# A change to a kernel

A Trainium2 kernel in Tile for eight cores. Each change is traced through the code before it is run; then its result is given, and at the end why.

## The inputs

From the reference program:

~~~python
kernel_name = 'mk_conv_preact_d1_conv_nchw256_20b66c'
_drawn_inputs = setup_float32
def setup_float32(seed: int = 0):
    np.random.seed(seed)
    _w = jnp.asarray
    def _rec_inputs():
        import jax
        import jax.numpy as jnp
        _gk = jax.random.key(0)
        x = -2.928e-05 + 0.1 * jax.random.normal(jax.random.fold_in(_gk, 1), (4, 256, 64, 64), jnp.float32)
        return x
    x = _rec_inputs()
    def _L0_conv_setup():
        import jax, jax.numpy as jnp
        import numpy as np
        B, C, H, W = (4, 256, 64, 64)
        CI = C // 2
        EPS = 1e-05
        key = jax.random.key(0)
        ks = jax.random.split(key, 3)
        return {'x': jax.random.normal(ks[0], (B, C, H, W), dtype=jnp.float32) * 0.1, 'g_w': jax.random.normal(ks[1], (CI, C), dtype=jnp.float32) * 0.05, 'g_b': jnp.zeros((CI,), dtype=jnp.float32), 'W_w': jax.random.normal(ks[2], (C, CI), dtype=jnp.float32) * 0.05, 'W_b': jnp.zeros((C,), dtype=jnp.float32), 'gamma': jnp.ones((C,), dtype=jnp.float32), 'beta': jnp.zeros((C,), dtype=jnp.float32)}
    _L0_conv_all = _L0_conv_setup()
    _L0_conv_in = {k: v for k, v in _L0_conv_all.items() if k in ('g_w', 'g_b', 'W_w', 'W_b', 'gamma', 'beta', )}
    del _L0_conv_all
    return {
        "x": x,
        "L0_conv_g_w": _L0_conv_in["g_w"],
        "L0_conv_g_b": _L0_conv_in["g_b"],
        "L0_conv_W_w": _L0_conv_in["W_w"],
        "L0_conv_W_b": _L0_conv_in["W_b"],
        "L0_conv_gamma": _L0_conv_in["gamma"],
        "L0_conv_beta": _L0_conv_in["beta"],
    }
def setup_float32(seed=0):
    import zlib
    import numpy as np
    out = dict(_drawn_inputs(seed))
    spreads = {'L0_conv_g_b': (0.0, 0.1),
     'L0_conv_W_b': (0.0, 0.1),
     'L0_conv_gamma': (1.0, 0.2),
     'L0_conv_beta': (0.0, 0.1)}
    factors = {}
    for name, (base, spread) in spreads.items():
        noise = np.random.default_rng([zlib.crc32(name.encode()), seed]).standard_normal(out[name].shape)
        drawn = base * np.exp(spread * noise) if base else spread * noise
        out[name] = jnp.asarray(drawn.astype(out[name].dtype))
    for name, factor in factors.items():
        out[name] = (out[name] * factor).astype(out[name].dtype)
    return out
def setup_inputs():
    return {k: jnp.asarray(v).astype(jnp.bfloat16) for k, v in setup_float32(0).items()}
~~~

## The kernel

This version passes the check below.

~~~python
import numpy as np
import concourse.bass as bass
from concourse import mybir
from concourse.libnrt import get_dma_mask_from_physical, logical_to_physical_core_id, PhysicalAddress
F32 = mybir.dt.float32
BF = mybir.dt.bfloat16
AF = mybir.ActivationFunctionType
ALU = mybir.AluOpType
AX = mybir.AxisListType
PS = bass.MemoryType.PSUM
POOL = mybir.EngineType.Pool
NP = 4096
NTOT = 4 * NP
S_SH, T_SH, N_MID = 46.0, -34.0, 256.0
DIRECT = {0: [0, 1, 4, 5], 1: [1, 4, 5], 2: [2, 3, 6, 7], 3: [3, 6, 7], 4: [6, 7], 5: [6, 7], 6: [], 7: []}
def input_shard_spec():
    return {}
def kernel(tc, ins, outs):
    nc = tc.nc
    x, out = ins["x"], outs[0]
    xv = x.rearrange("b (h p) y w -> p b h (y w)", p=128)
    ov = out.rearrange("b (h p) y w -> p b h (y w)", p=128)
    with tc.tile_pool(name="keep", bufs=1) as kp, tc.tile_pool(name="wk", bufs=2) as wk, \
            tc.tile_pool(name="sm", bufs=4) as sm, \
            tc.tile_pool(name="pf", bufs=2, space=PS) as pf, \
            tc.tile_pool(name="pa", bufs=4, space=PS) as pa:
        def ftile():
            return pf.tile([128, 1024], F32, name="f", tag="f")
        def atile():
            return pa.tile([128, 512], F32, name="acc", tag="acc")
        pid = nc.partition_id()
        batch = pid // 2
        half = pid % 2
        nhalf = (pid + 1) % 2
        offs = [half * 2048, half * 2048 + 1024, nhalf * 1024 + 1024, nhalf * 3072]
        xs = kp.tile([128, 2, NP], BF, name="xs")
        for g in range(4):
            for k in range(2 if g == 3 else 1):
                w = 512 if g == 3 else 1024
                nc.sync.dma_start(out=xs[:, :, g * 1024 + k * 512:g * 1024 + k * 512 + w],
                                  in_=xv[:, bass.ds(batch, 1), :, bass.ds(offs[g] + k * 512, w)])
        gwr = kp.tile([128, 256], BF, name="gwr")
        nc.sync.dma_start(out=gwr[:], in_=ins["L0_conv_g_w"][:, :])
        wwr = kp.tile([128, 2, 128], BF, name="wwr")
        nc.sync.dma_start(out=wwr[:], in_=ins["L0_conv_W_w"].rearrange("(h p) c -> p h c", p=128))
        gb2 = kp.tile([128, 2, 2], BF, name="gb2")
        nc.sync.dma_start(out=gb2[:, 0, :], in_=ins["L0_conv_gamma"].rearrange("(h p) -> p h", p=128))
        nc.sync.dma_start(out=gb2[:, 1, :], in_=ins["L0_conv_beta"].rearrange("(h p) -> p h", p=128))
        xr = kp.tile([128, 3, 2, NP], BF, name="xr")
        for b in range(2):
            for h in range(2):
                nc.sync.dma_start(out=xr[:, b, h, :], in_=xv[:, b + 1, h, :])
        cs = kp.tile([128, 2, 128], F32, name="cs")
        nc.gpsimd.memset(cs[:, 0], 0.125)
        nc.gpsimd.memset(cs[:, 1], 1.0)
        cgv = cs[:, 0].rearrange("p (j i) -> p j i", i=8)
        nc.gpsimd.affine_select(cgv, cgv, pattern=[[-8, 16], [0, 8]], compare_op=ALU.is_ge, fill=0.0, base=0, channel_multiplier=1)
        nc.gpsimd.affine_select(cgv, cgv, pattern=[[8, 16], [0, 8]], compare_op=ALU.is_ge, fill=0.0, base=7, channel_multiplier=-1)
        cg = kp.tile([128, 128], BF, name="cg")
        nc.gpsimd.tensor_copy(cg[:], cs[:, 0])
        nc.gpsimd.affine_select(cs[:, 1], cs[:, 1], pattern=[[-1, 128]], compare_op=ALU.is_equal, fill=0.0, base=0, channel_multiplier=1)
        idb = kp.tile([128, 128], BF, name="idb")
        nc.gpsimd.tensor_copy(idb[:], cs[:, 1])
        mhalf = kp.tile([128, 128], BF, name="mhalf")
        nc.gpsimd.memset(mhalf[:], -0.5)
        eps = kp.tile([128, 1], F32, name="eps")
        nc.vector.memset(eps[:], 1e-5)
        oneb = kp.tile([128, 1], BF, name="oneb")
        nc.vector.memset(oneb[:], 1.0)
        mh = kp.tile([128, 2], F32, name="mh")
        nc.vector.memset(mh[:], -0.5)
        wbias = kp.tile([128, 1], F32, name="wbias")
        nc.vector.memset(wbias[:], T_SH - N_MID / 2)
        st = kp.tile([128, 8, 6], F32, name="st")
        sa = kp.tile([128, 5], F32, name="sa")
        p1s = atile()
        for g in range(4):
            sl = slice(g * 1024, (g + 1) * 1024)
            for k in range(2):
                nc.vector.bn_stats(st[:, g * 2 + k, :], xs[:, 0, g * 1024 + k * 512:g * 1024 + (k + 1) * 512])
            for k in range(2 if g == 3 else 1):
                w = 512 if g == 3 else 1024
                junk = wk.tile([128, 1024], BF, name="junk", bufs=2)
                nc.scalar.activation(junk[:, :w], xs[:, 1, g * 1024 + k * 512:g * 1024 + k * 512 + w], AF.Square, accum_out=sa[:, g + k:g + k + 1])
            for k in range(2):
                nc.tensor.matmul(p1s[:], cg[:], xs[:, 1, g * 1024 + k * 512:g * 1024 + (k + 1) * 512],
                                 start=(g == 0 and k == 0), stop=(g == 3 and k == 1))
        s1 = kp.tile([128, 1], F32, name="s1")
        junk = wk.tile([128, 1024], BF, name="junk", bufs=2)
        nc.scalar.activation(junk[:, 0:512], p1s[:], AF.Identity, accum_out=s1[:])
        mv = kp.tile([128, 2, 2], F32, name="mv")
        nc.vector.tensor_reduce(mv[:, 1, 1:2], sa[:], axis=AX.X, op=ALU.add)
        nc.vector.bn_aggr(mv[:, 0, :], st[:].rearrange("p k s -> p (k s)"))
        msq = kp.tile([128, 1], F32, name="msq")
        nc.vector.tensor_tensor(msq[:], mv[:, 0, 0:1], mv[:, 0, 0:1], ALU.mult)
        nc.vector.tensor_tensor(mv[:, 0, 1:2], mv[:, 0, 1:2], msq[:], ALU.add)
        nc.vector.tensor_scalar(mv[:, 1, 1:2], mv[:, 1, 1:2], 1.0 / NP, None, op0=ALU.mult)
        nc.vector.memset(mv[:, 1, 0:1], 0.0)
        pg = atile()
        nc.tensor.matmul(pg[:, 0:4], cs[:, 0], mv[:].rearrange("p h s -> p (h s)"), start=True, stop=True)
        gm = kp.tile([128, 2, 2], F32, name="gm")
        nc.vector.tensor_copy(gm[:].rearrange("p h s -> p (h s)"), pg[:, :4])
        nc.vector.tensor_scalar(gm[:, 1, 0:1], s1[:], 1.0 / NP, None, op0=ALU.mult)
        ab = kp.tile([128, 2, 2], F32, name="ab")
        va = kp.tile([128, 2], F32, name="va")
        nc.vector.tensor_tensor(va[:], gm[:, :, 0], gm[:, :, 0], ALU.mult)
        nc.vector.scalar_tensor_tensor(va[:], gm[:, :, 1], 1e-5, va[:], op0=ALU.add, op1=ALU.subtract)
        nc.gpsimd.tensor_tensor(ab[:, 0, :], va[:], mh[:], ALU.pow)
        nc.vector.scalar_tensor_tensor(ab[:, 1, :], gm[:, :, 0], -1.0, ab[:, 0, :], op0=ALU.mult, op1=ALU.mult)
        aball = kp.tile([128, 8, 4], F32, name="aball")
        nc.gpsimd.memset(aball[:], 0.0)
        with tc.collective(replica_groups=[list(range(8))], shared_outs=[aball[:]], sems=1) as cc:
            cc.remote_dma_broadcast_einops(aball[:], ab[:].rearrange("p s h -> p (s h)"), remote_sem=cc.sems[0], repeat="R p f -> S p R f")
            cc.wait_inc(cc.sems[0], 16, acquire=[aball[:]], expected_ns=2000)
        gwT = kp.tile([128, 2, 128], BF, name="gwT")
        WT = kp.tile([128, 2, 128], BF, name="WT")
        for h in range(2):
            pt = atile()
            ptb = pt[:].bitcast(BF)
            nc.tensor.transpose(ptb[:, :128], gwr[:, h * 128:(h + 1) * 128], idb[:])
            nc.tensor.transpose(ptb[:, 128:256], wwr[:, h, :], idb[:])
            nc.scalar.copy(gwT[:, h, :], ptb[:, :128])
            nc.scalar.copy(WT[:, h, :], ptb[:, 128:256])
        UP = kp.tile([128, 16384], BF, name="UP")
        u = UP[:, 0:8192].rearrange("p (h n) -> p h n", h=2)
        phr = UP[:, 8192:16384].bitcast(F32)
        rb = kp.tile([128, 32], F32, name="rb")
        nn = kp.tile([128, 32], F32, name="nn")
        wcol = kp.tile([128, 32], F32, name="wcol")
        gk = kp.tile([128, 32, 132], BF, name="gk")
        u2s = {}
        def prelude(g):
            sl = slice(g * 1024, (g + 1) * 1024)
            eng = nc.vector if g % 2 == 0 else nc.gpsimd
            for h in range(2):
                eng.tensor_scalar(u[:, h, sl], xs[:, h, sl], ab[:, 0, h:h + 1], ab[:, 1, h:h + 1], op0=ALU.mult, op1=ALU.add)
            u2 = xr[:, 2, :, sl]
            for h in range(2):
                if g != 2:
                    eng.tensor_tensor(u2[:, h, :], u[:, h, sl], u[:, h, sl], ALU.mult)
                else:
                    nc.scalar.activation(u2[:, h, :], xs[:, h, sl], AF.Square, scale=ab[:, 0, h:h + 1], bias=ab[:, 1, h:h + 1])
        def prelude2(g):
            sl = slice(g * 1024, (g + 1) * 1024)
            u2 = xr[:, 2, :, sl]
            pn = atile()
            for k in range(8):
                for h in range(2):
                    nc.tensor.matmul(pn[:, k:k + 1], u2[:, h, k * 128:(k + 1) * 128], oneb[:], start=(h == 0), stop=(h == 1))
            ts = slice(g * 8, (g + 1) * 8)
            nc.vector.tensor_scalar(rb[:, ts], pn[:, :8], -0.5, S_SH, op0=ALU.mult, op1=ALU.add)
            nc.vector.tensor_scalar(nn[:, ts], pn[:, :8], N_MID + 130.0, None, op0=ALU.min)
            nc.scalar.activation(wcol[:, ts], nn[:, ts], AF.Exp, bias=wbias[:], scale=0.5)
            if g < 3:
                for k in range(2):
                    f = atile()
                    for h in range(2):
                        nc.tensor.matmul(f[:], mhalf[:], u2[:, h, k * 512:(k + 1) * 512], start=(h == 0), stop=(h == 1))
                    nc.scalar.copy(phr[:, g * 1024 + k * 512:g * 1024 + (k + 1) * 512], f[:])
            for k4 in range(2):
                f = atile()
                t4 = g * 8 + k4 * 4
                for k in range(4):
                    for h in range(2):
                        nc.tensor.matmul(f[:, k * 128:(k + 1) * 128], u[:, h, (t4 + k) * 128:(t4 + k + 1) * 128], gwT[:, h, :], start=(h == 0), stop=(h == 1))
                nc.vector.tensor_tensor(gk[:, t4:t4 + 4, 0:128], f[:].rearrange("p (k c) -> p k c", k=4),
                                        wcol[:, t4:t4 + 4].unsqueeze(2).broadcast_to([128, 4, 128]), ALU.mult)
            nc.gpsimd.tensor_copy(gk[:, ts, 128:129], wcol[:, ts].unsqueeze(2))
        for g in (0, 2, 1, 3):
            prelude(g)
        for g in (0, 2):
            prelude2(g)
        psend = kp.tile([128, 16, 129], F32, name="psend")
        precv = kp.tile([128, 16, 129], F32, name="precv")
        yT = kp.tile([128, 4, 512], BF, name="yT")
        ws = kp.tile([128, 2, 5, 6], F32, name="ws")
        wsall = kp.tile([128, 8, 60], F32, name="wsall")
        T = {}
        loads = [(h, k) for h in range(2) for k in range(2)]
        def qkdiag(j):
            e = wk.tile([128, 4, 512], BF, name="e", bufs=4)
            t = wk.tile([128, 16, 128], BF, name="T", bufs=9)
            keys, low = [], []
            for tt in range(2):
                f = ftile()
                for i in range(2):
                    r = tt * 2 + i
                    k0, c0 = j * 512 + r * 128, r * 128
                    fr = f[:, i * 512 + c0:(i + 1) * 512]
                    for h in range(2):
                        nc.tensor.matmul(fr, u[:, h, k0:k0 + 128], u[:, h, k0:(j + 1) * 512], start=(h == 0), stop=(h == 1))
                    fs = wk.tile([128, 512], F32, name="fs", tag="fs")
                    nc.vector.tensor_tensor(fs[:, c0:], fr, phr[:, k0:(j + 1) * 512], ALU.add)
                    nc.scalar.activation(e[:, r, c0:], fs[:, c0:], AF.Exp, bias=rb[:, j * 4 + r:j * 4 + r + 1])
                    keys.append((j * 4 + r, lambda q, r=r: e[:, r, q * 128:(q + 1) * 128], tuple(range(r, 4))))
                    if r < 3:
                        nc.sync.dma_start_transpose(out=t[:, r * 4 + r + 1:r * 4 + 4, :], in_=e[:, r, c0 + 128:])
            for c in range(1, 4):
                low.append((j * 4 + c, lambda q, c=c: t[:, q * 4 + c, :], tuple(range(c))))
            return keys, low
        def qkb(j, b):
            cj = slice(j * 512, (j + 1) * 512)
            e = wk.tile([128, 4, 512], BF, name="e", bufs=4)
            for tt in range(2):
                f = ftile()
                for i in range(2):
                    k0 = b * 512 + (tt * 2 + i) * 128
                    for h in range(2):
                        nc.tensor.matmul(f[:, i * 512:(i + 1) * 512], u[:, h, k0:k0 + 128], u[:, h, cj], start=(h == 0), stop=(h == 1))
                fs = wk.tile([128, 2, 512], F32, name="fs", tag="fs")
                nc.vector.tensor_tensor(fs[:], f[:].rearrange("p (i n) -> p i n", i=2),
                                        phr[:, cj].unsqueeze(1).broadcast_to([128, 2, 512]), ALU.add)
                for i in range(2):
                    kt = b * 4 + tt * 2 + i
                    nc.scalar.activation(e[:, tt * 2 + i, :], fs[:, i, :], AF.Exp, bias=rb[:, kt:kt + 1])
            t = wk.tile([128, 4, 4, 128], BF, name="T", bufs=9)
            nc.sync.dma_start_transpose(out=t[:].rearrange("p q c r -> p (q c) r"), in_=e[:].rearrange("p t n -> p (t n)"))
            T[(j, b)] = t
            if j > 1 and loads:
                lh, lk = loads.pop(0)
                lsl = slice(lk * 2048, (lk + 1) * 2048)
                tc.keep_in_program_order(nc.sync.dma_start(out=xr[:, 2, lh, lsl], in_=xv[:, 3, lh, lsl]))
            return [(b * 4 + t_, lambda q, e=e, t_=t_: e[:, t_, q * 128:(q + 1) * 128], (0, 1, 2, 3)) for t_ in range(4)]
        def tkeys(j, only=None):
            keys = []
            for (a, b), t in T.items():
                if b == j and only in (None, a):
                    keys += [(a * 4 + c, lambda q, t=t, c=c: t[:, q, c, :], (0, 1, 2, 3)) for c in range(4)]
            return keys
        def av(keys, acc, first, last, qs=(0, 1, 2, 3)):
            mm = [(kt, q, lhs) for kt, lhs, kq in keys for q in kq if q in qs]
            for n, (kt, q, lhs) in enumerate(mm):
                start = first and all(m[1] // 2 != q // 2 for m in mm[:n])
                stop = last and all(m[1] // 2 != q // 2 for m in mm[n + 1:])
                nc.tensor.matmul(acc[q // 2][:, (q % 2) * 256:(q % 2) * 256 + 129], lhs(q), gk[:, kt, :129], start=start, stop=stop)
        def aview(a):
            return a[:].rearrange("p (q c) -> p q c", q=2)[:, :, 0:129]
        stat_no = [0]
        def normalise(j, parts, q0=0):
            s, n = j - 4, 2 * len(parts)
            z = wk.tile([128, 4, 129], F32, name="z", bufs=1)
            for i, p in enumerate(parts):
                nc.vector.tensor_tensor(z[:, 2 * i:2 * i + 2, :], p, precv[:, s * 4 + q0 + 2 * i:s * 4 + q0 + 2 * i + 2, :], ALU.add)
            rd = sm.tile([128, 4, 1], F32, name="rd")
            nc.vector.tensor_scalar(z[:, :n, 128:129], z[:, :n, 128:129], 1e-37, None, op0=ALU.max)
            nc.vector.reciprocal(rd[:, :n], z[:, :n, 128:129])
            y = wk.tile([128, 4, 128], BF, name="y")
            if j == 4:
                nc.vector.tensor_tensor(y[:, :n], z[:, :n, 0:128], rd[:, :n].broadcast_to([128, n, 128]), ALU.mult)
            else:
                for q in range(n):
                    nc.scalar.activation(y[:, q, :], z[:, q, 0:128], AF.Copy, scale=rd[:, q, :])
            return y, rd
        def project(j, y, n=4, q0=0):
            s = j - 4
            f = ftile()
            fb = f[:, 0:512].bitcast(BF)
            for q in range(n):
                nc.tensor.transpose(fb[:, q * 128:(q + 1) * 128], y[:, q, :], idb[:])
            yt = yT[:, s, q0 * 128:(q0 + n) * 128]
            nc.vector.tensor_copy(yt, fb[:, 0:n * 128])
        def stats(j, n=4, q0=0):
            yt = yT[:, j - 4, q0 * 128:(q0 + n) * 128]
            f = ftile()
            for h in range(2):
                nc.tensor.matmul(f[:, h * 512:h * 512 + n * 128], WT[:, h, :], yt, start=True, stop=True)
            for h in range(2):
                nc.vector.bn_stats(ws[:, h, stat_no[0], :], f[:, h * 512:h * 512 + n * 128])
            stat_no[0] += 1
        def half_columns(js):
            for j in js:
                acc = [atile(), atile()]
                up, low = qkdiag(j)
                tk = tkeys(j)
                av(up, acc, True, False)
                for n, b in enumerate(DIRECT[j][1:]):
                    av(qkb(j, b), acc, False, n == len(DIRECT[j]) - 2 and not tk)
                    if n == 0:
                        av(low, acc, False, False)
                if tk:
                    av(tk, acc, False, True)
                for i in range(2):
                    nc.vector.tensor_copy(psend[:, j * 4 + 2 * i:j * 4 + 2 * i + 2, :], aview(acc[i]))
        half_columns((0, 1))
        prelude2(1)
        prelude2(3)
        yp = kp.tile([128, 8, 129], F32, name="yp")
        for j in (4, 5):
            acc = [atile(), atile()]
            av(tkeys(j), acc, True, True)
            for i in range(2):
                q0 = (j - 4) * 4 + 2 * i
                nc.scalar.copy(yp[:, q0:q0 + 2, :], aview(acc[i]))
        half_columns((2, 3))
        tiles = [(b, gg, h) for b in range(4) for gg in range(4) for h in range(2)]
        def res(b, gg, h):
            sl = slice(gg * 1024, (gg + 1) * 1024)
            return xs[:, h, sl] if b == 0 else xr[:, b - 1, h, sl]
        A1 = kp.tile([128, 4, 2], F32, name="A1")
        for b in range(4):
            nc.gpsimd.tensor_scalar(A1[:, b, :], aball[:, 2 * b, 0:2], 1.0, None, op0=ALU.add)
        for b, gg, h in tiles:
            nc.gpsimd.tensor_scalar(res(b, gg, h), res(b, gg, h), A1[:, b, h:h + 1], aball[:, 2 * b, 2 + h:3 + h], op0=ALU.mult, op1=ALU.add)
        tc.keep_in_program_order(nc.gpsimd.memset(wsall[:], 0.0))
        def arms():
            for arm in tc.SwitchCoreId([POOL], n=128):
                log = arm.logical
                base = log - log % 8
                def to(r):
                    me = logical_to_physical_core_id(log, 0)
                    ph = logical_to_physical_core_id(base + r, 0)
                    pa_ = PhysicalAddress.from_phys(ph)
                    mask = 0xFFFF if ph == me else get_dma_mask_from_physical(me, ph)
                    return dict(pid=pa_.pnc, routing_id=pa_.rid, dma_engine_mask=mask)
                n0 = 0
                for r in range(8):
                    a_, b_ = logical_to_physical_core_id(base + r, 0), logical_to_physical_core_id(base, 0)
                    n0 += 16 if a_ == b_ else bin(get_dma_mask_from_physical(a_, b_)).count("1")
                yield log % 8, to, n0
        with tc.collective(replica_groups=[list(range(8))], shared_outs=[precv[:]], sems=1, alternate_barrier_sems=True) as cc:
            (r_ex,) = cc.sems
            for rank, to, n0 in arms():
                peer = rank ^ 1
                d1 = 0 if rank % 2 else 8
                cc.remote_dma(precv[:, d1:d1 + 8, :], psend[:, 0:8, :], remote_sem=r_ex, **to(peer))
                d2 = 8 if rank % 2 else 0
                cc.remote_dma(precv[:, d2:d2 + 8, :], psend[:, 8:16, :], remote_sem=r_ex, **to(peer))
                cc.wait_inc(r_ex, 32, acquire=[precv[:]], expected_ns=3500)
        for i in range(2):
            nc.gpsimd.tensor_tensor(precv[:, 4 * i:4 * i + 4, :], precv[:, 4 * i:4 * i + 4, :], yp[:, 4 * i:4 * i + 4, :], ALU.add)
        def views(acc):
            return [aview(a) for a in acc]
        yall = UP[:].rearrange("p (r n) -> p r n", r=8)
        PEO = mybir.EngineType.PE
        with tc.manual_schedule(engines={PEO}):
            k46 = qkb(4, 6)
            k47 = qkb(4, 7)
            acc4 = [atile(), atile()]
            av(k46, acc4, True, False)
            k56 = qkb(5, 6)
            av(k47, acc4, False, True)
            acc6 = [atile(), atile()]
            av(tkeys(6, 2), acc6, True, False)
            k57 = qkb(5, 7)
            sdum = sm.tile([128, 1], F32, name="sdum")
            nc.scalar.activation(sdum[:], k57[3][1](3)[:, 0:1], AF.Sqrt)
            av(tkeys(6, 3), acc6, False, False)
            y4, _ = normalise(4, views(acc4))
            acc5 = [atile(), atile()]
            av(k56, acc5, True, False)
            project(4, y4)
            stats(4)
            av(k57, acc5, False, True)
            av(tkeys(6, 4), acc6, False, False)
            y5, _ = normalise(5, views(acc5))
            acc7 = [atile(), atile()]
            for a in (2, 3, 4):
                av(tkeys(7, a), acc7, a == 2, False)
            project(5, y5)
            stats(5)
            av(tkeys(6, 5), acc6, False, True)
            y6, rd6 = normalise(6, views(acc6))
            av(tkeys(7, 5), acc7, False, True, qs=(0, 1))
            av(tkeys(7, 5), acc7, False, True, qs=(2, 3))
            project(6, y6)
        with tc.collective(replica_groups=[list(range(8))], shared_outs=[UP[:], wsall[:]], sems=2, alternate_barrier_sems=True) as cc:
            r_y, r_m = cc.sems
            for rank, to, n0 in arms():
                for s in range(3):
                    cc.remote_dma(yall[:, rank, s * 512:(s + 1) * 512], yT[:, s, :], remote_sem=r_y, **to(0))
            y70, _ = normalise(7, views(acc7[:1]), 0)
            y71, _ = normalise(7, views(acc7[1:]), 2)
            project(7, y70, 2, 0)
            project(7, y71, 2, 2)
            stats(6)
            stats(7, 2, 0)
            stats(7, 2, 2)
            for rank, to, n0 in arms():
                cc.remote_dma(wsall[:, rank, :], ws[:].rearrange("p h k s -> p (h k s)"), remote_sem=r_m, **to(0))
                cc.remote_dma(yall[:, rank, 1536:2048], yT[:, 3, :], remote_sem=r_y, **to(0))
                if rank == 0:
                    cc.wait_inc(r_m, n0, acquire=[wsall[:]], expected_ns=1500)
                    cc.wait_inc(r_y, 4 * n0, acquire=[UP[:]], expected_ns=1800)
        SRC = {2: (0, 0), 3: (0, 1), 1: (1, 0), 0: (1, 1)}
        KIND = "BCBABCABCBACBCAB"
        with tc.If(pid == 0):
            mw = kp.tile([128, 2, 2], F32, name="mw")
            for h in range(2):
                nc.vector.bn_aggr(mw[:, h, :], wsall[:, :, h * 30:(h + 1) * 30])
            sd = kp.tile([128, 2], F32, name="sd")
            nc.scalar.activation(sd[:], mw[:, :, 1], AF.Sqrt, bias=eps[:])
            sc = kp.tile([128, 2], F32, name="sc")
            nc.vector.reciprocal(sc[:], sd[:])
            nc.vector.tensor_tensor(sc[:], sc[:], gb2[:, 0, :], ALU.mult)
            dg = kp.tile([128, 2, 128], BF, name="dg")
            for h in range(2):
                nc.vector.tensor_scalar(dg[:, h, :], cs[:, 1], sc[:, h:h + 1], None, op0=ALU.mult)
            tb = kp.tile([128, 2], F32, name="tb")
            nc.vector.tensor_tensor(tb[:], sc[:], mw[:, :, 0], ALU.mult)
            nc.vector.tensor_tensor(tb[:], gb2[:, 1, :], tb[:], ALU.subtract)
            Ws = kp.tile([128, 2, 128], BF, name="Ws")
            p1 = atile()
            for h in range(2):
                nc.tensor.matmul(p1[:, h * 128:(h + 1) * 128], wwr[:, h, :], dg[:, h, :], start=True, stop=True)
            nc.scalar.copy(Ws[:], p1[:, 0:256].rearrange("p (h c) -> p h c", h=2))
            for n, (b, gg, h) in enumerate(tiles):
                rr, part = SRC[gg]
                sl = slice(gg * 1024, (gg + 1) * 1024)
                r = res(b, gg, h)
                o = wk.tile([128, 1024], BF, name="o", tag="T", bufs=9)
                kind = KIND[n % 16]
                if kind == "B":
                    for k in range(2):
                        k5 = slice(k * 512, (k + 1) * 512)
                        f = atile()
                        nc.tensor.matmul(f[:], Ws[:, h, :], yall[:, 2 * b + rr, part * 1024 + k * 512:part * 1024 + (k + 1) * 512], start=True, stop=True)
                        nc.vector.scalar_tensor_tensor(o[:, k5], f[:], tb[:, h:h + 1], r[:, k5], op0=ALU.add, op1=ALU.add)
                else:
                    f = ftile()
                    for k in range(2):
                        k5 = slice(k * 512, (k + 1) * 512)
                        if kind == "C":
                            nc.tensor.matmul(f[:, k5], idb[:], r[:, k5], start=True, stop=False)
                        nc.tensor.matmul(f[:, k5], Ws[:, h, :], yall[:, 2 * b + rr, part * 1024 + k * 512:part * 1024 + (k + 1) * 512],
                                         start=(kind == "A"), stop=True)
                    nc.scalar.activation(o[:], f[:], AF.Identity, bias=tb[:, h:h + 1])
                    if kind == "A":
                        nc.vector.tensor_tensor(o[:], o[:], r, ALU.add)
                nc.sync.dma_start(out=ov[:, b, h, sl], in_=o[:])
~~~

## The check

Each version is built for the chip and then run in the instruction-level simulator with its race detector on. The run must end, and the outputs must be finite and agree with the reference within bounds. A version can fail by a data race, a semaphore race, a deadlock, NaN or inf, wrong values, a read of memory that it has not written, or a refusal by the build. The simulator fills memory that was never written with NaN and refuses most reads of bytes that still belong to an earlier tile. Tile gives a tile its slot at its first write; tiles of one tag take their slots in the order in which the code first writes them, while other ready work may be reordered; a deadlock over slots is found when the kernel is built.

## Change 1, to the kernel above

~~~diff
--- before.py
+++ after.py
@@ -128,7 +128,6 @@
         nn = kp.tile([128, 32], F32, name="nn")
         wcol = kp.tile([128, 32], F32, name="wcol")
         gk = kp.tile([128, 32, 132], BF, name="gk")
-        u2s = {}
         def prelude(g):
             sl = slice(g * 1024, (g + 1) * 1024)
             eng = nc.vector if g % 2 == 0 else nc.gpsimd
@@ -140,9 +139,8 @@
                     eng.tensor_tensor(u2[:, h, :], u[:, h, sl], u[:, h, sl], ALU.mult)
                 else:
                     nc.scalar.activation(u2[:, h, :], xs[:, h, sl], AF.Square, scale=ab[:, 0, h:h + 1], bias=ab[:, 1, h:h + 1])
-        def prelude2(g):
-            sl = slice(g * 1024, (g + 1) * 1024)
-            u2 = xr[:, 2, :, sl]
+        def norms(g):
+            u2 = xr[:, 2, :, g * 1024:(g + 1) * 1024]
             pn = atile()
             for k in range(8):
                 for h in range(2):
@@ -151,12 +149,15 @@
             nc.vector.tensor_scalar(rb[:, ts], pn[:, :8], -0.5, S_SH, op0=ALU.mult, op1=ALU.add)
             nc.vector.tensor_scalar(nn[:, ts], pn[:, :8], N_MID + 130.0, None, op0=ALU.min)
             nc.scalar.activation(wcol[:, ts], nn[:, ts], AF.Exp, bias=wbias[:], scale=0.5)
-            if g < 3:
-                for k in range(2):
-                    f = atile()
-                    for h in range(2):
-                        nc.tensor.matmul(f[:], mhalf[:], u2[:, h, k * 512:(k + 1) * 512], start=(h == 0), stop=(h == 1))
-                    nc.scalar.copy(phr[:, g * 1024 + k * 512:g * 1024 + (k + 1) * 512], f[:])
+            nc.vector.tensor_copy(gk[:, ts, 128:129], wcol[:, ts].unsqueeze(2))
+        def shifts(g):
+            u2 = xr[:, 2, :, g * 1024:(g + 1) * 1024]
+            for k in range(2):
+                f = atile()
+                for h in range(2):
+                    nc.tensor.matmul(f[:], mhalf[:], u2[:, h, k * 512:(k + 1) * 512], start=(h == 0), stop=(h == 1))
+                nc.scalar.copy(phr[:, g * 1024 + k * 512:g * 1024 + (k + 1) * 512], f[:])
+        def values(g):
             for k4 in range(2):
                 f = atile()
                 t4 = g * 8 + k4 * 4
@@ -165,11 +166,8 @@
                         nc.tensor.matmul(f[:, k * 128:(k + 1) * 128], u[:, h, (t4 + k) * 128:(t4 + k + 1) * 128], gwT[:, h, :], start=(h == 0), stop=(h == 1))
                 nc.vector.tensor_tensor(gk[:, t4:t4 + 4, 0:128], f[:].rearrange("p (k c) -> p k c", k=4),
                                         wcol[:, t4:t4 + 4].unsqueeze(2).broadcast_to([128, 4, 128]), ALU.mult)
-            nc.gpsimd.tensor_copy(gk[:, ts, 128:129], wcol[:, ts].unsqueeze(2))
         for g in (0, 2, 1, 3):
             prelude(g)
-        for g in (0, 2):
-            prelude2(g)
         psend = kp.tile([128, 16, 129], F32, name="psend")
         precv = kp.tile([128, 16, 129], F32, name="precv")
         yT = kp.tile([128, 4, 512], BF, name="yT")
@@ -267,41 +265,9 @@
             for h in range(2):
                 nc.vector.bn_stats(ws[:, h, stat_no[0], :], f[:, h * 512:h * 512 + n * 128])
             stat_no[0] += 1
-        def half_columns(js):
-            for j in js:
-                acc = [atile(), atile()]
-                up, low = qkdiag(j)
-                tk = tkeys(j)
-                av(up, acc, True, False)
-                for n, b in enumerate(DIRECT[j][1:]):
-                    av(qkb(j, b), acc, False, n == len(DIRECT[j]) - 2 and not tk)
-                    if n == 0:
-                        av(low, acc, False, False)
-                if tk:
-                    av(tk, acc, False, True)
-                for i in range(2):
-                    nc.vector.tensor_copy(psend[:, j * 4 + 2 * i:j * 4 + 2 * i + 2, :], aview(acc[i]))
-        half_columns((0, 1))
-        prelude2(1)
-        prelude2(3)
-        yp = kp.tile([128, 8, 129], F32, name="yp")
-        for j in (4, 5):
-            acc = [atile(), atile()]
-            av(tkeys(j), acc, True, True)
-            for i in range(2):
-                q0 = (j - 4) * 4 + 2 * i
-                nc.scalar.copy(yp[:, q0:q0 + 2, :], aview(acc[i]))
-        half_columns((2, 3))
-        tiles = [(b, gg, h) for b in range(4) for gg in range(4) for h in range(2)]
-        def res(b, gg, h):
-            sl = slice(gg * 1024, (gg + 1) * 1024)
-            return xs[:, h, sl] if b == 0 else xr[:, b - 1, h, sl]
-        A1 = kp.tile([128, 4, 2], F32, name="A1")
-        for b in range(4):
-            nc.gpsimd.tensor_scalar(A1[:, b, :], aball[:, 2 * b, 0:2], 1.0, None, op0=ALU.add)
-        for b, gg, h in tiles:
-            nc.gpsimd.tensor_scalar(res(b, gg, h), res(b, gg, h), A1[:, b, h:h + 1], aball[:, 2 * b, 2 + h:3 + h], op0=ALU.mult, op1=ALU.add)
-        tc.keep_in_program_order(nc.gpsimd.memset(wsall[:], 0.0))
+        def views(acc):
+            return [aview(a) for a in acc]
+        yall = UP[:].rearrange("p (r n) -> p r n", r=8)
         def arms():
             for arm in tc.SwitchCoreId([POOL], n=128):
                 log = arm.logical
@@ -317,6 +283,89 @@
                     a_, b_ = logical_to_physical_core_id(base + r, 0), logical_to_physical_core_id(base, 0)
                     n0 += 16 if a_ == b_ else bin(get_dma_mask_from_physical(a_, b_)).count("1")
                 yield log % 8, to, n0
+        PEO = mybir.EngineType.PE
+        yp = kp.tile([128, 8, 129], F32, name="yp")
+        def new():
+            return [atile(), atile()]
+        def send(j, acc):
+            for i in range(2):
+                nc.vector.tensor_copy(psend[:, j * 4 + 2 * i:j * 4 + 2 * i + 2, :], aview(acc[i]))
+        def keep(j, acc):
+            for i in range(2):
+                q0 = (j - 4) * 4 + 2 * i
+                nc.scalar.copy(yp[:, q0:q0 + 2, :], aview(acc[i]))
+        with tc.manual_schedule(engines={PEO}):
+            norms(0)
+            shifts(0)
+            k00, l00 = qkdiag(0)
+            values(0)
+            k01 = qkb(0, 1)
+            norms(2)
+            values(2)
+            acc0 = new()
+            av(k00, acc0, True, False)
+            k04 = qkb(0, 4)
+            av(k01, acc0, False, False)
+            k05 = qkb(0, 5)
+            av(k04, acc0, False, False)
+            av(l00, acc0, False, False)
+            k11, l11 = qkdiag(1)
+            av(k05, acc0, False, True)
+            send(0, acc0)
+            k14 = qkb(1, 4)
+            acc1 = new()
+            av(k11, acc1, True, False)
+            av(tkeys(1, 0), acc1, False, False)
+            norms(1)
+            k15 = qkb(1, 5)
+            shifts(1)
+            av(k14, acc1, False, False)
+            av(l11, acc1, False, False)
+            values(1)
+            k22, l22 = qkdiag(2)
+            av(k15, acc1, False, True)
+            send(1, acc1)
+            k23 = qkb(2, 3)
+            acc2 = new()
+            av(k22, acc2, True, False)
+            norms(3)
+            values(3)
+            k26 = qkb(2, 6)
+            av(k23, acc2, False, False)
+            accp = new()
+            av(tkeys(4, 0), accp, True, False)
+            shifts(2)
+            k27 = qkb(2, 7)
+            av(k26, acc2, False, False)
+            av(tkeys(4, 1), accp, False, True)
+            keep(4, accp)
+            k33, l33 = qkdiag(3)
+            av(l22, acc2, False, False)
+            av(k27, acc2, False, True)
+            send(2, acc2)
+            accp = new()
+            av(tkeys(5, 0), accp, True, False)
+            k36 = qkb(3, 6)
+            acc3 = new()
+            av(k33, acc3, True, False)
+            av(tkeys(3, 2), acc3, False, False)
+            k37 = qkb(3, 7)
+            av(k36, acc3, False, False)
+            av(l33, acc3, False, False)
+            av(tkeys(5, 1), accp, False, True)
+            keep(5, accp)
+            av(k37, acc3, False, True)
+            send(3, acc3)
+        tiles = [(b, gg, h) for b in range(4) for gg in range(4) for h in range(2)]
+        def res(b, gg, h):
+            sl = slice(gg * 1024, (gg + 1) * 1024)
+            return xs[:, h, sl] if b == 0 else xr[:, b - 1, h, sl]
+        A1 = kp.tile([128, 4, 2], F32, name="A1")
+        for b in range(4):
+            nc.gpsimd.tensor_scalar(A1[:, b, :], aball[:, 2 * b, 0:2], 1.0, None, op0=ALU.add)
+        for b, gg, h in tiles:
+            nc.gpsimd.tensor_scalar(res(b, gg, h), res(b, gg, h), A1[:, b, h:h + 1], aball[:, 2 * b, 2 + h:3 + h], op0=ALU.mult, op1=ALU.add)
+        tc.keep_in_program_order(nc.gpsimd.memset(wsall[:], 0.0))
         with tc.collective(replica_groups=[list(range(8))], shared_outs=[precv[:]], sems=1, alternate_barrier_sems=True) as cc:
             (r_ex,) = cc.sems
             for rank, to, n0 in arms():
@@ -328,10 +377,6 @@
                 cc.wait_inc(r_ex, 32, acquire=[precv[:]], expected_ns=3500)
         for i in range(2):
             nc.gpsimd.tensor_tensor(precv[:, 4 * i:4 * i + 4, :], precv[:, 4 * i:4 * i + 4, :], yp[:, 4 * i:4 * i + 4, :], ALU.add)
-        def views(acc):
-            return [aview(a) for a in acc]
-        yall = UP[:].rearrange("p (r n) -> p r n", r=8)
-        PEO = mybir.EngineType.PE
         with tc.manual_schedule(engines={PEO}):
             k46 = qkb(4, 6)
             k47 = qkb(4, 7)
~~~

### Trace

1. The diff, hunk by hunk.
 - Hunks 1 to 4: `u2s` goes. `prelude2` splits into `norms` (one acc bank; rb, nn, wcol, column 128 of gk), `shifts` (two acc banks; phr) and `values` (two acc banks; gk). The gk column copy moves from gpsimd to vector.
 - Hunk 5: the early `prelude2` calls for g = 0 and 2 go.
 - Hunk 6: `half_columns` and the yp loop go; `views`, `yall` move up.
 - Hunk 7: `new`, `send`, `keep`, and a block `with tc.manual_schedule(engines={PEO})` holding all first-half PE work; tiles, A1 and the residual updates follow it.
 - Hunk 8: later duplicates of `views`, `yall`, `PEO` go.
 Tags touched: acc (4 one-bank slots), f (2 two-bank slots), e (4), T (9), fs (2). No semaphore is changed.

2. Names. `views` and `yall` are defined after `UP` and `aview`; `PEO` and `arms` precede their uses. `psend`, `ws`, `wsall` are allocated above. The moved gk copy reads wcol (SBUF, F32) and writes gk (BF) on vector, which is legal. Closed.

3. T dictionary. `tkeys(1, 0)` needs (0,1), made by `k01`. `tkeys(4, 0)` needs `k04`; `tkeys(4, 1)` needs `k14`; `tkeys(5, 0)` needs `k05`; `tkeys(5, 1)` needs `k15`; `tkeys(3, 2)` needs `k23`. Each stands earlier in the code. Closed.

4. Are inputs written before use? `k00` and `k01` use rb of key tiles 0 to 7 from `norms(0)` and phr 0 to 1023 from `shifts(0)`. `k04`, `k05` use rb 16 to 23 from `norms(2)`, which precedes them. `k22`, `k23` use rb 8 to 15 (`norms(1)`) and phr from 1024 (`shifts(1)`). `k26`, `k27` use rb 24 to 31 (`norms(3)`); their phr is 1024 to 1535, group 1. gk for groups 0, 2, 1, 3 is written before the matching `av`. Closed.

5. e slots, 4. Order: k00, k01, k04, k05, k11, k14, k15, k22, k23, k26, k27, k33, k36, k37. k11 needs k00 released: `av(k00, ...)` precedes `qkdiag(1)`. Middle: k23 needs k11, read by `av(k11, ...)` earlier. k27 needs k15, read before `send(1, acc1)`. Last: k37 needs k26, read by `av(k26, acc2, ...)`. Closed.

6. T slots, 9. The tenth, t26, replaces t00, whose last reader `av(l00, ...)` is earlier. t27 replaces t01, read by `tkeys(1, 0)`. t33 replaces t11, read by `l11` before it. t36 replaces t04, read by `tkeys(4, 0)`. t37 replaces t14, whose reader `av(tkeys(4, 1), accp, False, True)` is before it. In the next block t46 and t47 replace t22 and t05, read by `l22` and `tkeys(5, 0)`. Closed.

7. acc slots, 4, first stretch. `norms(0)`, `shifts(0)`, `values(0)`, `norms(2)`, `values(2)` each hand a bank to vector or scalar and let it go. acc0 takes two at `av(k00, ...)` and keeps them to `send(0, acc0)`; no other acc tile is written between. acc1 takes two at `av(k11, ...)`. `norms(1)`, `shifts(1)` and `values(1)` rotate through the two slots that acc0 freed. acc1 ends at `send(1, acc1)`. This stretch closes.

8. acc slots, second stretch. `av(k22, acc2, True, False)` writes both tiles of acc2: key row 0 has q 0 to 3, so `acc[q // 2]` takes 0 and 1. Two slots are held. `norms(3)` and `values(3)` use and free the other two. Then `av(tkeys(4, 0), accp, True, False)` has q in (0, 1, 2, 3), so both accp tiles get their first write: 2 + 2 = 4 of 4. The next acc writer is `shifts(2)`, whose `f = atile()` needs a fifth slot. Can one of the four come free first?

9. acc2 is still accumulated into by `av(k26, acc2, ...)`, `av(l22, ...)` and `av(k27, acc2, False, True)`, then read by `send(2, acc2)`. All of those matmuls stand after `shifts(2)`. accp is finished by `av(tkeys(4, 1), accp, False, True)` and read by `keep(4, accp)`, also after it. No earlier instruction is the last accessor of any of the four tiles.

10. Might PE run those finishing matmuls before the shifts? Dependence alone would permit it: k27 adds phr of group 1, not group 2. But the block is `tc.manual_schedule(engines={PEO})`, which fixes PE to the written order. The first shifts matmul therefore waits for a slot whose release waits on PE instructions behind it. The pool is `bufs=4` in `pa`, so nothing else supplies a bank, and the f tag is a separate pool already filling the other 4 banks (2 × 4 KiB per partition of 16 KiB). This is a cycle at every schedule that keeps that order.

11. Remaining stretch. After `keep(4, ...)` and `send(2, ...)`, a second accp (two) and acc3 (two) fill four slots, and no further acc tile is asked for before `keep(5, accp)` and `send(3, acc3)`. This would fit.

12. u2 against the loads of batch 3. With `j > 1 and loads`, `k23` loads xr[:, 2, 0, 0:2048] and `k26` loads xr[:, 2, 0, 2048:4096]. Is group 2 of u2 still needed? `shifts(2)` reads `xr[:, 2, :, 2048:3072]` and is written after `qkb(2, 6)`. Its h = 0 half would follow the DMA and read raw x instead of u squared, spoiling phr for columns 2048 to 3071, used by j = 4 and 5. The removed order did all `prelude2` before the first such load. This is a second fault, of finite wrong values, met only if the kernel were built and run.

13. Weighing. The riskiest point is `shifts(2)` placed between the first and last matmuls of both acc2 and accp. The slot cycle is certain under the manual PE order and is found when the kernel is built; the overwritten u2 comes later, at run time. The forecast is a deadlock over the acc slots, reported by the build.

Verdict before the run: it deadlocks (chance of passing: 2 in 100).

### Result

The version deadlocked.

~~~text
concourse.bass_interp.DeadlockException: Deadlock detected!
Tile acc_845 (needed by I-846, InstMatmult from kernel.py::158) is waiting for a slot of tag 'acc' (without tag= or offset=, a tile's tag is its name) of pool 'pa' (bufs=4); all of that tag's slots are held by acc_736, acc_737, acc_827, acc_828.
If the tiles on a line above must be live at the same time, raise bufs= for their tag or give some of them another tag.
Core 0, ins I-847, InstMatmult from kernel.py::158 deadlocked waiting for instruction I-846, InstMatmult from kernel.py::158 to start in instruction I-847
Core 0, ins I-848, InstTensorCopy from kernel.py::159 deadlocked waiting for instruction I-847, InstMatmult from kernel.py::158 to complete in instruction I-848
Core 0, ins I-850, InstMatmult from kernel.py::158 deadlocked waiting for instruction I-847, InstMatmult from kernel.py::158 to start in instruction I-850
Core 0, ins I-852, InstTensorCopy from kernel.py::159 deadlocked waiting for instruction I-851, InstMatmult from kernel.py::158 to complete in instruction I-852
Core 0, ins I-855, InstMatmult from kernel.py::207 deadlocked waiting for instruction I-851, InstMatmult from kernel.py::158 to start in instruction I-855
Core 0, ins I-856, InstMatmult from kernel.py::207 deadlocked waiting for instruction I-855, InstMatmult from concourse/ker
~~~

## Trying a fix

Steps 8 to 10 found this: `acc_845`, needed by I-846 at line 158, is the bank of `shifts(2)`; `acc_736`, `acc_737` are acc2 and `acc_827`, `acc_828` are accp. Step 12's overwrite of u2 by the load in `k26` needs the same call moved earlier.

~~~diff
--- before.py
+++ after.py
@@ -331,9 +331,9 @@
             norms(3)
             values(3)
+            shifts(2)
             k26 = qkb(2, 6)
             av(k23, acc2, False, False)
             accp = new()
             av(tkeys(4, 0), accp, True, False)
-            shifts(2)
             k27 = qkb(2, 7)
             av(k26, acc2, False, False)
~~~

Before `k26` only acc2 holds acc slots, two of four; `norms(3)`, `values(3)` and `shifts(2)` rotate through the other two. accp then takes two, and no acc tile is asked for until `keep(4, accp)` and `send(2, acc2)`. The `k26` load now follows every read of u2 in columns 2048 to 4095. The e and T orders are unchanged and close. The remaining risk is an ordering effect of the long manual PE block, which looks small. Chance of passing: 88 in 100.

The patched version passed the check.

The patched version passed, so moving `shifts(2)` ahead of `k26` cures the slot cycle for the check; it was not run on a chip. The pass does not show step 12's fault by itself, since one move answers both. All the manual interleaving stays except that this call stands one stretch earlier, no longer between `accp`'s first matmuls and `k27`. By the slot count it could also stand after `values(1)`, where only `acc1` holds a pair.

## Why change 1 failed

The rule comes from Tile: a tile takes its slot at its first write and keeps it until its last access. `manual_schedule(engines={PEO})` then holds PE to the written order, so a matmul that waits for a slot cannot be passed by the matmuls that would free it. In the first kernel `prelude2(2)` ran before any accumulator pair existed.

On a chip. The build stops while the instructions are being ordered, so no program exists and nothing reaches a chip.

The trace in hindsight. Steps 8 to 10 decided it, by the right cause. Step 10 took the meaning of `manual_schedule` from its name; its code is not printed, and the deadlock bears it out. Two details are false. Step 1: "Hunk 8"; that diff prints seven hunks, and the early `prelude2` calls go in the fourth. Step 4: `k00` and `k01` use "phr 0 to 1023"; with j = 0 they read columns 0 to 511. Step 12's second fault holds in the code; no run showed its wrong values. The patched version lacks it, as `shifts(2)` now precedes the load in `k26`. The load in `k23` still comes before `shifts(2)`, but it writes only columns 0 to 2047.

To carry over. When matmuls are interleaved by hand under a pinned PE order, count the live tiles of the tag at each new tile's first write, and check that a slot is free or that the last access of some tile holding one depends only on PE work written before that write.
